# A change to a kernel

A Trainium2 kernel in Tile for eight cores. Each change is traced through the code before it is run; then its result is given, and at the end why.

## The inputs

From the reference program:

~~~python
kernel_name = 'mk_adaln_d1_jaxref_r4_8ba7d6'
~~~

The reference program's inputs, by name, type and shape, before any split over the cores:

~~~text
L0_attn_x: bfloat16 [1, 4096, 256]
L0_attn_Wq: bfloat16 [256, 256]
L0_attn_Wk: bfloat16 [256, 256]
L0_attn_Wv: bfloat16 [256, 256]
L0_attn_Wo: bfloat16 [256, 256]
L0_ffn_ln_scale: bfloat16 [256]
L0_ffn_ln_bias: bfloat16 [256]
L0_ffn_attn_w: bfloat16 [256, 256]
L0_ffn_attn_b: bfloat16 [256]
L0_ffn_gate_w: bfloat16 [8, 256]
L0_ffn_w1: bfloat16 [8, 256, 1024]
L0_ffn_b1: bfloat16 [8, 1024]
L0_ffn_w2: bfloat16 [8, 1024, 256]
L0_ffn_b2: bfloat16 [8, 256]
L0_ffn_next_w: bfloat16 [256, 256]
L0_ffn_next_b: bfloat16 [256]
L0_c: bfloat16 [1, 256]
L0_wmod: bfloat16 [256, 1536]
~~~

## The kernel

This version passes the check below.

~~~python
import numpy as np
import ml_dtypes
import concourse.bass as bass
from concourse import mybir
FP32 = mybir.dt.float32
BF16 = mybir.dt.bfloat16
ALU = mybir.AluOpType
ACT = mybir.ActivationFunctionType
ENG = mybir.EngineType
SHIFT = 45.0
SCALE = 0.25
S, D, H, HD = 4096, 256, 16, 16
def input_shard_spec():
    return {}
def _consts():
    bf = ml_dtypes.bfloat16
    inv = 1.0 / 10000.0 ** (np.arange(0, HD, 2, dtype=np.float64) / HD)
    ang = np.arange(S, dtype=np.float64)[:, None] * inv[None, :]
    cos = np.repeat(np.cos(ang), 2, axis=1).T
    sin = np.repeat(np.sin(ang), 2, axis=1).T
    ktab = np.tile(np.concatenate([cos, sin], 0), (4, 1)).astype(np.float32)
    qtab = np.zeros((8, 128, 2, 512), np.float32)
    for i in range(8):
        qtab[i, :, 0] = np.tile(cos[:, i::8], (8, 1))
        qtab[i, :, 1] = np.tile(sin[:, i::8], (8, 1))
    ident = np.eye(128, dtype=np.float32)
    pk = np.zeros((128, 256), np.float32)
    qa = np.zeros((128, 256), np.float32)
    qb = np.zeros((128, 256), np.float32)
    for g2 in range(2):
        for g in range(4):
            base = g2 * 64 + g * 16
            col = g2 * 128 + g * 32
            for d in range(16):
                pk[base + d, col + d] = 1
                pk[base + d, col + 16 + d] = 1
                qa[base + d, col + d] = 1
                qb[base + d, col + 16 + d] = 1
                if d % 2 == 0:
                    qb[base + d + 1, col + d] = -1
                    qa[base + d + 1, col + 16 + d] = 1
                else:
                    qb[base + d - 1, col + d] = 1
                    qa[base + d - 1, col + 16 + d] = -1
    perm = np.concatenate([pk, qa, qb, ident], 1).astype(bf)
    mA = np.zeros((8, 128, 128), np.float32)
    mI = np.zeros((128, 16), np.float32)
    p = np.arange(128)
    for g in range(4):
        mI[32 * g : 32 * g + 16] = np.eye(16)
        for i in range(8):
            for jj in range(16):
                mA[i, 32 * g + jj] = np.where(p > 8 * jj + i, -1e30, 0.0)
    ei = np.zeros((128, 2, 128), np.float32)
    for t2 in range(2):
        for e4 in range(4):
            ei[t2 * 4 + e4, t2, e4 * 32 : e4 * 32 + 32] = 1
    return ktab, qtab, perm, mA.astype(bf), mI.astype(bf), ei.astype(bf), ident
def _pack(segs):
    units, cur, room = [], [], 512
    for kt, lo, hi in segs:
        while lo < hi:
            n = min(room, hi - lo)
            cur.append((kt, lo, lo + n))
            lo += n
            room -= n
            if room == 0:
                units.append(cur)
                cur, room = [], 512
    if cur:
        units.append(cur)
    return units
UNITS_A = _pack([(kt, 16 * kt, 512) for kt in range(32)])
UNITS_B = _pack(
    [(kt, 16 * kt, 384) for kt in range(24)] + [(kt, max(384, 16 * kt), 512) for kt in range(32)]
)
def kernel(tc, ins, outs):
    nc = tc.nc
    out = outs[0]
    x = ins["L0_attn_x"][0]
    ktab, qtab, perm, mA, mI, ei, identf = _consts()
    ktab_d = nc.inline_tensor(ktab, name="ktab_c")
    qtab_d = nc.inline_tensor(qtab, name="qtab_c")
    perm_d = nc.inline_tensor(perm, name="perm_c")
    mA_d = nc.inline_tensor(mA, name="mask_a_c")
    mI_d = nc.inline_tensor(mI, name="mask_i_c")
    ei_d = nc.inline_tensor(ei, name="ei_c")
    idf_d = nc.inline_tensor(identf, name="identf_c")
    pid = nc.sync.partition_id()
    with (
        tc.sbuf_pool(name="const", bufs=1) as cp,
        tc.sbuf_pool(name="work", bufs=2) as wp,
        tc.sbuf_pool(name="pbuf", bufs=5) as pp,
        tc.psum_pool(name="ps_s", bufs=2) as ps_s,
        tc.psum_pool(name="ps_o", bufs=1) as ps_o,
        tc.psum_pool(name="ps_m", bufs=2) as ps_m,
        tc.manual_schedule(engines={ENG.PE, ENG.Activation, ENG.DVE}),
    ):
        early_cm = tc.sbuf_pool(name="early", bufs=1)
        ep = early_cm.__enter__()
        def psm(dt=FP32):
            return ps_m.tile([128, 512 if dt == FP32 else 1024], dt, name="m", tag="m")
        perm_t = cp.tile([128, 896], BF16, name="perm_t")
        ident = perm_t[:, 768:896]
        cT = cp.tile([128, 2], BF16, name="cT")
        wk_n = ep.tile([128, 2, 256], BF16, name="wk_n", tag="wkn")
        wq_n = ep.tile([128, 2, 256], BF16, name="wq_n", tag="wqn")
        wv_n = ep.tile([128, 2, 256], BF16, name="wv_n", tag="wvn")
        wmod = ep.tile([128, 2, 1536], BF16, name="wmod")
        x_own = cp.tile([128, 4, 256], BF16, name="x_own")
        xc = [None] * 8
        ct = [None] * 8
        qt_t = ep.tile([128, 2, 512], FP32, name="qt_t")
        mA_t = cp.tile([128, 128], BF16, name="mA_t")
        mI_t = cp.tile([128, 16], BF16, name="mI_t")
        ei_t = cp.tile([128, 2, 128], BF16, name="ei_t")
        idf = cp.tile([128, 128], FP32, name="idf")
        w1 = cp.tile([128, 8, 2, 1024], BF16, name="w1")
        b1p = cp.tile([128, 1024], BF16, name="b1p")
        b2p = cp.tile([128, 256], BF16, name="b2p")
        nbp = cp.tile([128, 256], BF16, name="nbp")
        one0 = cp.tile([128, 128], BF16, name="one0")
        lnsc = cp.tile([128, 2], BF16, name="lnsc")
        lnbi = cp.tile([128, 2], BF16, name="lnbi")
        attb = cp.tile([128, 2], BF16, name="attb")
        def ldw(t, name, eng):
            eng.dma_start(out=t[:], in_=ins[name].rearrange("(k p) d -> p k d", p=128))
        def ldx(c, eng=nc.sync):
            xc[c] = ep.tile([128, 4, 256], BF16, name=f"x{c}", tag="x", bufs=3)
            eng.dma_start(out=xc[c][:], in_=x[512 * c : 512 * c + 512, :].rearrange("(t p) d -> p t d", p=128))
        def ldct(c):
            ct[c] = ep.tile([128, 512], FP32, name=f"ct{c}", tag="ct", bufs=2)
            nc.sync.dma_start(out=ct[c][:], in_=ktab_d[:, 512 * c : 512 * c + 512])
        wm = ins["L0_wmod"].rearrange("(k p) d -> p k d", p=128)
        nc.sync.dma_start(
            out=x_own[:],
            in_=x.rearrange("(t p i) d -> i p t d", i=8, p=128)[bass.ds(pid, 1)].rearrange("i p t d -> p (i t) d"),
        )
        ldx(0, nc.scalar)
        ldw(wk_n, "L0_attn_Wk", nc.scalar)
        nc.sync.dma_start(out=perm_t[:], in_=perm_d[:, :])
        ldw(wq_n, "L0_attn_Wq", nc.scalar)
        nc.scalar.dma_start(out=cT[:], in_=ins["L0_c"][0, :].rearrange("(k p) -> p k", p=128))
        nc.scalar.dma_start(out=wmod[:, :, 0:512], in_=wm[:, :, 0:512])
        ldct(0)
        nc.sync.dma_start(out=qt_t[:], in_=qtab_d[bass.ds(pid, 1)].rearrange("i p a n -> p (i a) n"))
        ldw(wv_n, "L0_attn_Wv", nc.sync)
        nc.sync.dma_start(out=mA_t[:], in_=mA_d[bass.ds(pid, 1)].rearrange("i p n -> p (i n)"))
        nc.sync.dma_start(out=mI_t[:], in_=mI_d[:, :])
        ldx(1)
        ldct(1)
        ldx(2)
        def late_loads():
            nc.sync.dma_start(out=wmod[:, :, 512:1536], in_=wm[:, :, 512:1536])
            nc.sync.dma_start(out=idf[:], in_=idf_d[:, :])
            nc.sync.dma_start(out=ei_t[:], in_=ei_d[:, :, :])
            nc.sync.dma_start(out=b1p[0:8, :], in_=ins["L0_ffn_b1"][:, :])
            nc.sync.dma_start(out=b2p[0:8, :], in_=ins["L0_ffn_b2"][:, :])
            nc.sync.dma_start(out=nbp[0:1, :], in_=ins["L0_ffn_next_b"].rearrange("(o d) -> o d", o=1))
            for t, n in ((lnsc, "L0_ffn_ln_scale"), (lnbi, "L0_ffn_ln_bias"), (attb, "L0_ffn_attn_b")):
                nc.sync.dma_start(out=t[:], in_=ins[n].rearrange("(k p) -> p k", p=128))
        def load_w1():
            for e in range(8):
                nc.sync.dma_start(out=w1[:, e], in_=ins["L0_ffn_w1"][e].rearrange("(k p) h -> p k h", p=128))
        nhalf = cp.tile([128, 8], FP32, name="nhalf")
        nc.gpsimd.memset(nhalf[:], -0.5)
        zer = cp.tile([128, 128], BF16, name="zer")
        nc.gpsimd.memset(zer[:], 0.0)
        c32 = cp.tile([128, 2], FP32, name="c32")
        ex = cp.tile([128, 2], FP32, name="ex")
        sc = cp.tile([128, 2], BF16, name="sc")
        nc.gpsimd.tensor_copy(out=c32[:], in_=cT[:])
        nc.scalar.activation(out=ex[:], in_=c32[:], func=ACT.Exp, scale=-1.0)
        modc = cp.tile([128, 4], FP32, name="modc")
        def silu():
            nc.vector.tensor_scalar(out=ex[:], in0=ex[:], scalar1=1.0, scalar2=None, op0=ALU.add)
            nc.vector.reciprocal(out=ex[:], in_=ex[:])
            nc.vector.tensor_mul(sc[:], c32[:], ex[:])
        def mod_cols():
            mps = psm()
            for m in range(4):
                for k in range(2):
                    nc.tensor.matmul(
                        mps[:, m : m + 1], lhsT=wmod[:, k, 128 * m : 128 * m + 128], rhs=sc[:, k : k + 1],
                        start=(k == 0), stop=(k == 1),
                    )
            nc.scalar.copy(out=modc[:, 0:2], in_=mps[:, 0:2])
            nc.scalar.activation(out=modc[:, 2:4], in_=mps[:, 2:4], func=ACT.Identity, bias=1.0)
        WK = ep.tile([128, 2, 512], BF16, name="WK")
        WQA = ep.tile([128, 2, 512], BF16, name="WQA")
        WQB = ep.tile([128, 2, 512], BF16, name="WQB")
        WV = ep.tile([128, 2, 256], BF16, name="WV")
        def wprep(dst, src, po, n, banks):
            for dk in range(2):
                for hf in range(2):
                    nc.tensor.matmul(
                        banks[dk][:, hf * n : hf * n + n], lhsT=src[:, hf, 128 * dk : 128 * dk + 128],
                        rhs=perm_t[:, po : po + n], start=True, stop=True,
                    )
            for dk in range(2):
                nc.scalar.copy(out=dst[:, dk, :], in_=banks[dk][:, 0 : 2 * n])
        def sbanks():
            sp = ps_s.tile([128, 2, 512], FP32, name="sp", tag="sp")
            return [sp[:, 0, :], sp[:, 1, :]]
        def rstd(mv, nt, name, pool):
            ve = pool.tile([128, nt], FP32, name="ve_" + name, tag=f"ve{nt}")
            rs = pool.tile([128, nt], FP32, name="rs_" + name, tag=f"rs{nt}")
            nc.vector.tensor_scalar(out=ve[:], in0=mv[:, :, 1], scalar1=1e-5, scalar2=None, op0=ALU.add)
            nc.gpsimd.tensor_tensor(out=rs[:], in0=ve[:], in1=nhalf[:, 0:nt], op=ALU.pow)
            return rs
        Z = {}
        def normed(src, name, key):
            st = wp.tile([128, 4, 6], FP32, name="st_" + name, tag="st4")
            mv = wp.tile([128, 4, 2], FP32, name="mv_" + name, tag="mv4")
            for t in range(2):
                nc.vector.bn_stats(out=st[:, t, :], in_=src[:, t, :])
            yield
            for t in range(2, 4):
                nc.vector.bn_stats(out=st[:, t, :], in_=src[:, t, :])
            for t in range(4):
                nc.vector.bn_aggr(out=mv[:, t, :], in_=st[:, t, :])
            rs = rstd(mv, 4, name, wp)
            yield
            z = ep.tile([128, 4, 256], BF16, name="z_" + name, tag="z4", bufs=3)
            Z[key] = z
            for t in range(4):
                nc.vector.tensor_scalar(
                    out=z[:, t, :], in0=src[:, t, :], scalar1=mv[:, t, 0:1], scalar2=rs[:, t : t + 1],
                    op0=ALU.subtract, op1=ALU.mult,
                )
                if t % 2:
                    yield
        def step(g):
            if g is not None:
                next(g, None)
        hT = [ep.tile([128, 2, 512], BF16, name=f"hT{c}", tag=f"hT{c}") for c in range(8)]
        hTo = ep.tile([128, 2, 512], BF16, name="hTo")
        def transp(z, dst, act=False):
            ps = psm(BF16)
            for dk in range(2):
                for t in range(4):
                    nc.tensor.transpose(
                        ps[:, dk * 512 + t * 128 : dk * 512 + t * 128 + 128], z[:, t, 128 * dk : 128 * dk + 128], ident
                    )
            for dk in range(2):
                if act:
                    nc.scalar.activation(
                        out=dst[:, dk, :], in_=ps[:, dk * 512 : dk * 512 + 512], func=ACT.Identity,
                        scale=modc[:, 2 + dk : 3 + dk], bias=modc[:, dk : dk + 1],
                    )
                else:
                    nc.vector.tensor_scalar(
                        out=dst[:, dk, :], in0=ps[:, dk * 512 : dk * 512 + 512],
                        scalar1=modc[:, 2 + dk : 3 + dk], scalar2=modc[:, dk : dk + 1], op0=ALU.mult, op1=ALU.add,
                    )
        KT = [[cp.tile([128, 512], BF16, name=f"KT{G}_{c}", tag=f"KT{G}_{c}") for c in range(8)] for G in range(4)]
        QT = [cp.tile([128, 512], BF16, name=f"QT{G}", tag=f"QT{G}") for G in range(4)]
        VA = [cp.tile([128, 4, 16, 17], BF16, name=f"VA{c}", tag=f"VA{c}") for c in range(8)]
        def kproj(G, c):
            ps = psm()
            for dk in range(2):
                nc.tensor.matmul(
                    ps[:], lhsT=WK[:, dk, 128 * G : 128 * G + 128], rhs=hT[c][:, dk, :], start=(dk == 0), stop=(dk == 1)
                )
            nc.vector.tensor_tensor(out=KT[G][c][:], in0=ps[:], in1=ct[c][:], op=ALU.mult)
        def vproj(c, half):
            ps = psm()
            for tt in range(2):
                t = half * 2 + tt
                for dk in range(2):
                    nc.tensor.matmul(
                        ps[:, tt * 256 : tt * 256 + 256], lhsT=hT[c][:, dk, 128 * t : 128 * t + 128], rhs=WV[:, dk, :],
                        start=(dk == 0), stop=(dk == 1),
                    )
            nc.vector.tensor_copy(
                out=VA[c][:, 2 * half : 2 * half + 2, :, 0:16],
                in_=ps[:].rearrange("p (t h d) -> p t h d", t=2, h=16),
            )
        def qproj(G):
            pa, pb = psm(), psm()
            for w, ps in ((WQA, pa), (WQB, pb)):
                for dk in range(2):
                    nc.tensor.matmul(
                        ps[:], lhsT=w[:, dk, 128 * G : 128 * G + 128], rhs=hTo[:, dk, :], start=(dk == 0), stop=(dk == 1)
                    )
            ta = ep.tile([128, 512], FP32, name="ta", tag="ta")
            tb = ep.tile([128, 512], FP32, name="tb", tag="tb")
            nc.vector.tensor_tensor(out=ta[:], in0=pa[:], in1=qt_t[:, 0, :], op=ALU.mult)
            nc.vector.tensor_tensor(out=tb[:], in0=pb[:], in1=qt_t[:, 1, :], op=ALU.mult)
            nc.vector.tensor_tensor(out=QT[G][:], in0=ta[:], in1=tb[:], op=ALU.add)
        nc.gpsimd.memset(VA[0][:, :, :, 16:17], 1.0)
        n0, no = normed(xc[0], "x0", 0), normed(x_own, "own", "own")
        wprep(WQA, wq_n, 256, 256, sbanks())
        ob0 = [ps_o.tile([128, 512], FP32, name=f"wt{k}", tag=f"ot{k}") for k in range(2)]
        wprep(WQB, wq_n, 512, 256, ob0)
        step(no)
        step(no)
        step(n0)
        silu()
        step(no)
        step(no)
        step(n0)
        mod_cols()
        transp(Z["own"], hTo, act=True)
        wprep(WK, wk_n, 0, 256, sbanks())
        step(n0)
        step(n0)
        transp(Z[0], hT[0])
        qproj(0)
        kproj(0, 0)
        wprep(WV, wv_n, 768, 128, sbanks())
        kproj(1, 0)
        qproj(1)
        n1 = normed(xc[1], "x1", 1)
        step(n1)
        step(n1)
        for t in (b1p, b2p, nbp, one0):
            nc.gpsimd.memset(t[:], 0.0)
        nc.gpsimd.memset(one0[0:1, :], 1.0)
        for c in range(1, 8):
            nc.gpsimd.memset(VA[c][:, :, :, 16:17], 1.0)
        late_loads()
        GA = cp.tile([128, 256], FP32, name="GA")
        SB = cp.tile([128, 256], FP32, name="SB")
        CB1 = cp.tile([128, 256], FP32, name="CB1")
        GB = cp.tile([128, 256], FP32, name="GB")
        WOP = cp.tile([128, 2, 256], BF16, name="WOP")
        WA = cp.tile([128, 2, 256], BF16, name="WA")
        WN = cp.tile([128, 2, 256], BF16, name="WN")
        def bg_mod():
            scb = ep.tile([128, 2, 128], BF16, name="scb")
            nc.vector.tensor_copy(out=scb[:], in_=sc[:].unsqueeze(2).to_broadcast([128, 2, 128]))
            tmp = ep.tile([128, 2, 256], FP32, name="gtmp")
            for i, (d0, d1) in enumerate(((GA, SB), (CB1, GB))):
                ps = psm()
                for k in range(2):
                    nc.tensor.matmul(
                        ps[:], lhsT=scb[:, k, :], rhs=wmod[:, k, 512 + 512 * i : 1024 + 512 * i],
                        start=(k == 0), stop=(k == 1),
                    )
                for j, d in enumerate((d0, d1)):
                    src = ps[:, 256 * j : 256 * j + 256]
                    if d is SB:
                        nc.vector.tensor_copy(out=d[:], in_=src)
                    elif d is CB1:
                        nc.vector.tensor_scalar(out=d[:], in0=src, scalar1=1.0, scalar2=None, op0=ALU.add)
                    else:
                        nc.vector.tensor_scalar(
                            out=tmp[:, 0, :], in0=src, scalar1=0.0, scalar2=2.0, op0=ALU.is_ge, op1=ALU.mult
                        )
                        nc.vector.tensor_scalar(
                            out=tmp[:, 1, :], in0=src, scalar1=-1.0, scalar2=None, op0=ALU.mult
                        )
                        nc.vector.tensor_tensor(out=tmp[:, 1, :], in0=tmp[:, 1, :], in1=src, op=ALU.max)
                        nc.vector.tensor_scalar(
                            out=tmp[:, 1, :], in0=tmp[:, 1, :], scalar1=0.25, scalar2=None, op0=ALU.max
                        )
                        nc.vector.scalar_tensor_tensor(
                            out=d[:], in0=tmp[:, 0, :], scalar=-1.0, in1=tmp[:, 1, :], op0=ALU.add, op1=ALU.mult
                        )
                yield
        def bg_wt(dst, src, gain):
            ps = psm(BF16)
            for k in range(2):
                for hf in range(2):
                    nc.tensor.transpose(
                        ps[:, k * 256 + hf * 128 : k * 256 + hf * 128 + 128], src[:, hf, 128 * k : 128 * k + 128], ident
                    )
            for k in range(2):
                if gain is None:
                    nc.vector.tensor_copy(out=dst[:, k, :], in_=ps[:, 256 * k : 256 * k + 256])
                else:
                    nc.vector.tensor_tensor(out=dst[:, k, :], in0=ps[:, 256 * k : 256 * k + 256], in1=gain[:], op=ALU.mult)
            yield
        def bg_chunk(c, nx):
            transp(Z[c], hT[c])
            step(nx)
            yield
            kproj(0, c)
            step(nx)
            yield
            vproj(c, 0)
            step(nx)
            yield
            vproj(c, 1)
            step(nx)
            yield
            kproj(1, c)
            yield
        def bg_all():
            vproj(0, 0)
            step(n1)
            yield
            vproj(0, 1)
            step(n1)
            yield
            for c in range(1, 8):
                if c + 2 < 8:
                    ldx(c + 2)
                if c + 1 < 8:
                    ldct(c + 1)
                nx = normed(xc[c + 1], f"x{c + 1}", c + 1) if c + 1 < 8 else None
                yield from bg_chunk(c, nx)
            ldct(0)
            load_w1()
            for G in (2, 3):
                qproj(G)
                yield
                kproj(G, 0)
                yield
        def bg_b():
            wo_n = ep.tile([128, 2, 256], BF16, name="wo_n", tag="wkn")
            wa_n = ep.tile([128, 2, 256], BF16, name="wa_n", tag="wqn")
            wn_n = ep.tile([128, 2, 256], BF16, name="wn_n", tag="wvn")
            ldw(wo_n, "L0_attn_Wo", nc.sync)
            ldw(wa_n, "L0_ffn_attn_w", nc.sync)
            ldw(wn_n, "L0_ffn_next_w", nc.sync)
            for c in range(1, 8):
                if c == 1:
                    ldct(1)
                if c < 7:
                    ldct(c + 1)
                for G in (2, 3):
                    kproj(G, c)
                    yield
                if c == 3:
                    yield from bg_mod()
                    yield from bg_wt(WOP, wo_n, GA)
            yield from bg_wt(WA, wa_n, None)
            yield from bg_wt(WN, wn_n, None)
            early_cm.__exit__(None, None, None)
            late_cm = tc.sbuf_pool(name="late", bufs=1, reuse_waits="tile")
            lp = late_cm.__enter__()
            late.append(late_cm)
            late.append(lp)
            w2 = lp.tile([128, 8, 8, 256], BF16, name="w2")
            late.append(w2)
            for e in range(8):
                nc.sync.dma_start(out=w2[:, e], in_=ins["L0_ffn_w2"][e].rearrange("(k p) d -> p k d", p=128))
            ready.append(1)
        late = []
        ready = []
        OD = [cp.tile([128, 512], FP32, name=f"OD{G}", tag=f"OD{G}") for G in range(4)]
        bgq = []
        clock = [0]
        def add_bg(g):
            bgq.append([0, g])
        def bg():
            for ent in bgq:
                if ent[0] <= clock[0]:
                    try:
                        d = next(ent[1])
                        ent[0] = clock[0] + (d or 0)
                        return True
                    except StopIteration:
                        bgq.remove(ent)
                        return bg()
            return False
        def scores(unit, G, pr):
            sp = ps_s.tile([128, 2, 512], FP32, name="sp", tag="sp")
            off = 0
            offs = []
            for kt, lo, hi in unit:
                n = hi - lo
                c, kk = kt // 4, kt % 4
                diag = lo == 16 * kt
                for hh in range(2):
                    g = 2 * pr + hh
                    r = slice(32 * g, 32 * g + 32)
                    nc.tensor.matmul(
                        sp[:, hh, off : off + n], lhsT=KT[G][c][r, 128 * kk : 128 * kk + 128], rhs=QT[G][r, lo:hi],
                        start=True, stop=not diag, skip_group_check=True,
                    )
                if diag:
                    for hh in range(2):
                        g = 2 * pr + hh
                        r = slice(32 * g, 32 * g + 32)
                        nc.tensor.matmul(
                            sp[:, hh, off : off + 16], lhsT=mA_t[r, :], rhs=mI_t[r, :],
                            start=False, stop=True, skip_group_check=True,
                        )
                offs.append((kt, off, lo, hi))
                off += n
            pt = pp.tile([128, 2, 512], BF16, name="pt", tag="pt")
            nc.scalar.activation(out=pt[:, :, 0:off], in_=sp[:, :, 0:off], func=ACT.Exp, scale=SCALE, bias=-SHIFT)
            return (G, pr, offs, pt)
        def pv(ot, item):
            for n_i in range(len(item[0][2])):
                for G, pr, offs, pt in item:
                    kt, off, lo, hi = offs[n_i]
                    c, kk = kt // 4, kt % 4
                    for hh in range(2):
                        g = 2 * pr + hh
                        nc.tensor.matmul(
                            ot[G][32 * g : 32 * g + 17, lo:hi], lhsT=VA[c][:, kk, 4 * G + g, :],
                            rhs=pt[:, hh, off : off + hi - lo], start=False, stop=(kt == 31), skip_group_check=True,
                        )
        OT = {}
        pend = []
        def flush(hook):
            it = pend.pop(0)
            G = it[0][0]
            if G not in OT:
                OT[G] = ps_o.tile([128, 512], FP32, name=f"ot{G}", tag=f"ot{G % 2}")
                nc.tensor.matmul(
                    OT[G][:], lhsT=zer[:], rhs=KT[0][0][:], start=True, stop=False, skip_group_check=True
                )
            pv(OT, it)
            for kt, off, lo, hi in it[0][2]:
                if kt % 8 == 7 and lo // 128 == kt // 8:
                    t = kt // 8
                    nc.vector.tensor_copy(out=OD[G][:, 128 * t : 128 * t + 128], in_=OT[G][:, 128 * t : 128 * t + 128])
                    hook(G, t)
        def run_pass(units, groups, rate, hook, acc=0.0):
            for unit in units:
                for G in groups:
                    clock[0] += 1
                    a = scores(unit, G, 0)
                    if len(pend) >= 2:
                        flush(hook)
                    acc += rate / 2
                    if acc >= 1:
                        acc -= 1
                        bg()
                    b = scores(unit, G, 1)
                    acc += rate / 2
                    if acc >= 1:
                        acc -= 1
                        bg()
                    pend.append([a, b])
        add_bg(bg_all())
        run_pass(UNITS_A, (0, 1), 1.25, lambda G, t: None, acc=-0.5)
        add_bg(bg_b())
        X2 = [cp.tile([128, 256], FP32, name=f"X2_{t}", tag=f"X2_{t}") for t in range(4)]
        XA = [cp.tile([128, 2, 128], BF16, name=f"XA_{t}", tag=f"XA_{t}") for t in range(4)]
        def post(t, fast=False):
            pt = psm()
            for G in range(4):
                nc.tensor.transpose(pt[:, 128 * G : 128 * G + 128], OD[G][:, 128 * t : 128 * t + 128], idf[:])
            ov = pt[:].rearrange("p (h d) -> p h d", d=32)
            rec = wp.tile([128, 16], FP32, name="rec")
            nc.vector.reciprocal(out=rec[:], in_=ov[:, :, 16])
            on = wp.tile([128, 16, 16], BF16, name="on")
            nc.vector.tensor_tensor(
                out=on[:], in0=ov[:, :, 0:16], in1=rec[:].unsqueeze(2).to_broadcast([128, 16, 16]), op=ALU.mult
            )
            yield 2
            p2 = psm(BF16)
            onf = on[:].rearrange("p h d -> p (h d)")
            for k in range(2):
                nc.tensor.transpose(p2[:, 128 * k : 128 * k + 128], onf[:, 128 * k : 128 * k + 128], ident)
            onT = wp.tile([128, 256], BF16, name="onT")
            nc.vector.tensor_copy(out=onT[:], in_=p2[:, 0:256])
            yield 1
            p3 = psm()
            for k in range(2):
                nc.tensor.matmul(
                    p3[:, 0:256], lhsT=onT[:, 128 * k : 128 * k + 128], rhs=WOP[:, k, :], start=(k == 0), stop=(k == 1)
                )
            nc.vector.tensor_tensor(out=X2[t][:], in0=p3[:, 0:256], in1=x_own[:, t, :], op=ALU.add)
            st = wp.tile([128, 6], FP32, name="st1", tag="st1")
            mv = wp.tile([128, 1, 2], FP32, name="mv1", tag="mv1")
            nc.vector.bn_stats(out=st[:], in_=X2[t][:])
            nc.vector.bn_aggr(out=mv[:, 0, :], in_=st[:])
            rs = rstd(mv, 1, f"a{t}", wp)
            y = wp.tile([128, 256], FP32, name="y")
            nc.vector.scalar_tensor_tensor(
                out=y[:], in0=X2[t][:], scalar=mv[:, 0, 0:1], in1=CB1[:], op0=ALU.subtract, op1=ALU.mult
            )
            yield 1
            fl = wp.tile([128, 256], FP32, name="fl")
            nc.vector.scalar_tensor_tensor(
                out=fl[:], in0=y[:], scalar=rs[:, 0:1], in1=SB[:], op0=ALU.mult, op1=ALU.add
            )
            flb = wp.tile([128, 256], BF16, name="flb")
            if fast:
                nc.scalar.copy(out=flb[:], in_=fl[:])
            else:
                nc.gpsimd.tensor_copy(out=flb[:], in_=fl[:])
            st2 = wp.tile([128, 6], FP32, name="st2", tag="st1")
            mv2 = wp.tile([128, 1, 2], FP32, name="mv2", tag="mv1")
            nc.vector.bn_stats(out=st2[:], in_=fl[:])
            nc.vector.bn_aggr(out=mv2[:, 0, :], in_=st2[:])
            rs2 = rstd(mv2, 1, f"b{t}", wp)
            yield 1
            z2 = wp.tile([128, 256], BF16, name="z2")
            nc.vector.tensor_scalar(
                out=z2[:], in0=fl[:], scalar1=mv2[:, 0, 0:1], scalar2=rs2[:, 0:1], op0=ALU.subtract, op1=ALU.mult
            )
            yield 1
            p4 = psm(BF16)
            for k in range(2):
                nc.tensor.transpose(p4[:, 128 * k : 128 * k + 128], z2[:, 128 * k : 128 * k + 128], ident)
            zT = wp.tile([128, 2, 128], BF16, name="zT")
            for k in range(2):
                if fast and k == 0:
                    nc.scalar.activation(
                        out=zT[:, k, :], in_=p4[:, 128 * k : 128 * k + 128], func=ACT.Identity,
                        scale=lnsc32[:, k : k + 1], bias=lnbi32[:, k : k + 1],
                    )
                else:
                    nc.vector.tensor_scalar(
                        out=zT[:, k, :], in0=p4[:, 128 * k : 128 * k + 128],
                        scalar1=lnsc32[:, k : k + 1], scalar2=lnbi32[:, k : k + 1], op0=ALU.mult, op1=ALU.add,
                    )
            yield 1
            p5 = psm()
            for m in range(2):
                o = p5[:, 128 * m : 128 * m + 128]
                nc.tensor.matmul(o, lhsT=flb[:, 128 * m : 128 * m + 128], rhs=ident, start=True, stop=False)
                for k in range(2):
                    nc.tensor.matmul(o, lhsT=WA[:, k, 128 * m : 128 * m + 128], rhs=zT[:, k, :], start=False, stop=(k == 1))
            for m in range(2):
                if fast and m == 0:
                    nc.scalar.activation(
                        out=XA[t][:, m, :], in_=p5[:, 128 * m : 128 * m + 128], func=ACT.Identity,
                        bias=attb32[:, m : m + 1],
                    )
                else:
                    nc.vector.tensor_scalar(
                        out=XA[t][:, m, :], in0=p5[:, 128 * m : 128 * m + 128], scalar1=attb32[:, m : m + 1],
                        scalar2=None, op0=ALU.add,
                    )
            yield 1
        lnsc32 = cp.tile([128, 2], FP32, name="lnsc32")
        lnbi32 = cp.tile([128, 2], FP32, name="lnbi32")
        attb32 = cp.tile([128, 2], FP32, name="attb32")
        nc.gpsimd.tensor_copy(out=lnsc32[:], in_=lnsc[:])
        nc.gpsimd.tensor_copy(out=lnbi32[:], in_=lnbi[:])
        nc.gpsimd.tensor_copy(out=attb32[:], in_=attb[:])
        posts = []
        HP = [None] * 4
        def ffn1_mm(t, mh, o_all):
            e0 = 4 * (t % 2)
            for mm in range(4):
                m = mh * 4 + mm
                o = o_all[:, 128 * mm : 128 * mm + 128]
                nc.tensor.matmul(
                    o, lhsT=b1p[:, 128 * m : 128 * m + 128], rhs=ei_t[:, t % 2, :], start=True, stop=False,
                    skip_group_check=True,
                )
                for e in range(4):
                    for k in range(2):
                        nc.tensor.matmul(
                            o[:, 32 * e : 32 * e + 32], lhsT=w1[:, e0 + e, k, 128 * m : 128 * m + 128],
                            rhs=XA[t][:, k, 32 * e : 32 * e + 32], start=False, stop=(k == 1), skip_group_check=True,
                        )
        def pre_ffn(t):
            yield from post(t)
            while not ready:
                yield 1
            HP[t] = late[1].tile([128, 2, 512], FP32, name=f"HP{t}", tag=f"HP{t}")
            for mh in range(2):
                ps = psm()
                ffn1_mm(t, mh, ps)
                nc.vector.tensor_copy(out=HP[t][:, mh, :], in_=ps[:])
                yield 1
        def hook(G, t):
            if G == 3:
                if t < 3:
                    g = pre_ffn(t)
                    add_bg(g)
                else:
                    g = post(t, fast=True)
                posts.append(g)
        run_pass(UNITS_B, (2, 3), 2.0, hook)
        while pend:
            flush(hook)
        late_cm, lp, w2 = late
        obA = lp.tile([128, 512], BF16, name="obA")
        ob = [obA[:, 256 * t : 256 * t + 256] for t in range(2)]
        ob += [lp.tile([128, 256], BF16, name=f"ob{t}", tag=f"ob{t}")[:] for t in (2, 3)]
        evA = lp.tile([128, 8, 512], BF16, name="evA")
        ev2 = lp.tile([128, 8, 256], BF16, name="ev2")
        ev3 = lp.tile([128, 8, 256], BF16, name="ev3")
        slot = [0]
        def pst(dt=FP32):
            slot[0] += 1
            n = 512 if dt == FP32 else 1024
            if slot[0] % 2:
                return psm(dt)
            k = (slot[0] // 2) % 2
            return ps_o.tile([128, n], dt, name="ox", tag=f"ot{k}")
        def ffn(t):
            hg = lp.tile([128, 8, 128], BF16, name="hg", tag="hg", bufs=3)
            e0 = 4 * (t % 2)
            hv = hg[:].rearrange("p m n -> p (m n)")
            if HP[t] is not None:
                for mh in range(2):
                    nc.scalar.activation(out=hv[:, 512 * mh : 512 * mh + 512], in_=HP[t][:, mh, :], func=ACT.Gelu)
            else:
                ps = ps_s.tile([128, 2, 512], FP32, name="sp", tag="sp")
                for mh in range(2):
                    ffn1_mm(t, mh, ps[:, mh, :])
                    nc.scalar.activation(out=hv[:, 512 * mh : 512 * mh + 512], in_=ps[:, mh, :], func=ACT.Gelu)
            yield
            p6 = pst()
            nc.tensor.matmul(p6[:, 0:256], lhsT=ei_t[:, t % 2, :], rhs=b2p[:], start=True, stop=False, skip_group_check=True)
            for m in range(8):
                for e in range(4):
                    nc.tensor.matmul(
                        p6[32 * e : 32 * e + 32, 0:256], lhsT=hg[:, m, 32 * e : 32 * e + 32], rhs=w2[:, e0 + e, m, :],
                        start=False, stop=(m == 7), skip_group_check=True,
                    )
            eo = wp.tile([128, 256], BF16, name="eo")
            nc.vector.tensor_copy(out=eo[:], in_=p6[:, 0:256])
            yield
            p7 = pst(BF16)
            for k in range(2):
                nc.tensor.transpose(p7[:, 128 * k : 128 * k + 128], eo[:, 128 * k : 128 * k + 128], ident)
            eoT = wp.tile([128, 256], BF16, name="eoT")
            nc.vector.tensor_copy(out=eoT[:], in_=p7[:, 0:256])
            yield
            p8 = pst()
            nc.tensor.matmul(p8[:, 0:256], lhsT=one0[:], rhs=nbp[:], start=True, stop=False)
            for k in range(2):
                nc.tensor.matmul(
                    p8[:, 0:256], lhsT=eoT[:, 128 * k : 128 * k + 128], rhs=WN[:, k, :], start=False, stop=(k == 1)
                )
            ge = wp.tile([128, 256], FP32, name="ge")
            nc.scalar.activation(out=ge[:], in_=p8[:, 0:256], func=ACT.Gelu)
            nc.vector.tensor_tensor(out=ge[:], in0=ge[:], in1=GB[:], op=ALU.mult)
            nc.vector.tensor_tensor(out=ob[t], in0=ge[:], in1=X2[t][:], op=ALU.add)
            yield
        def gather(dst, src, rows):
            with tc.collective(replica_groups=[list(range(8))], shared_outs=[dst], sems=1) as cc:
                (recv,) = cc.sems
                inc = cc.remote_dma_broadcast_einops(dst, src, remote_sem=recv, repeat="R p f -> S p R f")
                cc.wait_inc(recv, inc, acquire=[dst])
            for t, e in rows:
                nc.sync.dma_start(out=out[0, 1024 * t : 1024 * t + 1024, :].rearrange("(p i) d -> p i d", i=8), in_=e)
        def drain(n):
            while bgq and n:
                clock[0] += 4
                bg()
                n -= 1
        p3 = posts[3]
        f = [ffn(t) for t in range(3)]
        next(p3)
        drain(1)
        next(p3)
        next(f[0])
        next(p3)
        next(f[1])
        drain(2)
        next(p3)
        drain(100)
        next(f[0])
        next(p3)
        next(f[1])
        next(f[0])
        next(p3)
        next(f[0])
        next(p3, None)
        next(f[2])
        f3 = ffn(3)
        next(f3)
        next(f[1])
        next(f[1])
        gather(evA[:], obA[:], [(t, evA[:, :, 256 * t : 256 * t + 256]) for t in range(2)])
        next(f[2])
        next(f3)
        next(f[2])
        next(f3)
        next(f[2])
        gather(ev2[:], ob[2], [(2, ev2[:])])
        next(f3)
        gather(ev3[:], ob[3], [(3, ev3[:])])
        late_cm.__exit__(None, None, None)
~~~

## The check

Each version is built for the chip and then run in the instruction-level simulator with its race detector on. The run must end, and the outputs must be finite and agree with the reference within bounds. A version can fail by a data race, a semaphore race, a deadlock, NaN or inf, wrong values, a read of memory that it has not written, or a refusal by the build. The simulator fills memory that was never written with NaN and refuses most reads of bytes that still belong to an earlier tile. Tile gives a tile its slot at its first write; tiles of one tag take their slots in the order in which the code first writes them, while other ready work may be reordered; a deadlock over slots is found when the kernel is built.

## Change 1, to the kernel above

~~~diff
--- before.py
+++ after.py
@@ -44,13 +44,15 @@
                     qa[base + d - 1, col + 16 + d] = -1
     perm = np.concatenate([pk, qa, qb, ident], 1).astype(bf)
     mA = np.zeros((8, 128, 128), np.float32)
-    mI = np.zeros((128, 16), np.float32)
+    mI = np.zeros((128, 18), np.float32)
     p = np.arange(128)
-    for g in range(4):
-        mI[32 * g : 32 * g + 16] = np.eye(16)
+    for h in range(2):
+        mI[64 * h : 64 * h + 16, 0:16] = np.eye(16)
+        mI[64 * h : 64 * h + 32, 16] = 1
+        mI[64 * h + 32 : 64 * h + 64, 17] = 1
         for i in range(8):
             for jj in range(16):
-                mA[i, 32 * g + jj] = np.where(p > 8 * jj + i, -1e30, 0.0)
+                mA[i, 64 * h + jj] = np.where(p > 8 * jj + i, -1e30, 0.0)
     ei = np.zeros((128, 2, 128), np.float32)
     for t2 in range(2):
         for e4 in range(4):
@@ -112,7 +114,7 @@
         ct = [None] * 8
         qt_t = ep.tile([128, 2, 512], FP32, name="qt_t")
         mA_t = cp.tile([128, 128], BF16, name="mA_t")
-        mI_t = cp.tile([128, 16], BF16, name="mI_t")
+        mI_t = cp.tile([128, 18], BF16, name="mI_t")
         ei_t = cp.tile([128, 2, 128], BF16, name="ei_t")
         idf = cp.tile([128, 128], FP32, name="idf")
         w1 = cp.tile([128, 8, 2, 1024], BF16, name="w1")
@@ -171,6 +173,8 @@
         sc = cp.tile([128, 2], BF16, name="sc")
         nc.gpsimd.tensor_copy(out=c32[:], in_=cT[:])
         nc.scalar.activation(out=ex[:], in_=c32[:], func=ACT.Exp, scale=-1.0)
+        par = cp.tile([128, 2], FP32, name="par")
+        nc.gpsimd.tensor_copy(out=par[:], in_=mI_t[:, 16:18])
         modc = cp.tile([128, 4], FP32, name="modc")
         def silu():
             nc.vector.tensor_scalar(out=ex[:], in0=ex[:], scalar1=1.0, scalar2=None, op0=ALU.add)
@@ -254,7 +258,7 @@
                         scalar1=modc[:, 2 + dk : 3 + dk], scalar2=modc[:, dk : dk + 1], op0=ALU.mult, op1=ALU.add,
                     )
         KT = [[cp.tile([128, 512], BF16, name=f"KT{G}_{c}", tag=f"KT{G}_{c}") for c in range(8)] for G in range(4)]
-        QT = [cp.tile([128, 512], BF16, name=f"QT{G}", tag=f"QT{G}") for G in range(4)]
+        QT = [cp.tile([128, 2, 512], BF16, name=f"QT{G}", tag=f"QT{G}") for G in range(4)]
         VA = [cp.tile([128, 4, 16, 17], BF16, name=f"VA{c}", tag=f"VA{c}") for c in range(8)]
         def kproj(G, c):
             ps = psm()
@@ -287,7 +291,12 @@
             tb = ep.tile([128, 512], FP32, name="tb", tag="tb")
             nc.vector.tensor_tensor(out=ta[:], in0=pa[:], in1=qt_t[:, 0, :], op=ALU.mult)
             nc.vector.tensor_tensor(out=tb[:], in0=pb[:], in1=qt_t[:, 1, :], op=ALU.mult)
-            nc.vector.tensor_tensor(out=QT[G][:], in0=ta[:], in1=tb[:], op=ALU.add)
+            tq = ep.tile([128, 512], BF16, name="tq", tag="tq")
+            nc.vector.tensor_tensor(out=tq[:], in0=ta[:], in1=tb[:], op=ALU.add)
+            for k in range(2):
+                nc.vector.tensor_scalar(
+                    out=QT[G][:, k, :], in0=tq[:], scalar1=par[:, k : k + 1], scalar2=None, op0=ALU.mult
+                )
         nc.gpsimd.memset(VA[0][:, :, :, 16:17], 1.0)
         n0, no = normed(xc[0], "x0", 0), normed(x_own, "own", "own")
         wprep(WQA, wq_n, 256, 256, sbanks())
@@ -422,12 +431,17 @@
                     ldct(c + 1)
                 for G in (2, 3):
                     kproj(G, c)
-                    yield
+                    yield 1
+                if c == 2:
+                    for _ in bg_mod():
+                        yield 1
                 if c == 3:
-                    yield from bg_mod()
-                    yield from bg_wt(WOP, wo_n, GA)
-            yield from bg_wt(WA, wa_n, None)
-            yield from bg_wt(WN, wn_n, None)
+                    for _ in bg_wt(WOP, wo_n, GA):
+                        yield 1
+            for _ in bg_wt(WA, wa_n, None):
+                yield 1
+            for _ in bg_wt(WN, wn_n, None):
+                yield 1
             early_cm.__exit__(None, None, None)
             late_cm = tc.sbuf_pool(name="late", bufs=1, reuse_waits="tile")
             lp = late_cm.__enter__()
@@ -465,18 +479,16 @@
                 c, kk = kt // 4, kt % 4
                 diag = lo == 16 * kt
                 for hh in range(2):
-                    g = 2 * pr + hh
-                    r = slice(32 * g, 32 * g + 32)
+                    r = slice(64 * hh, 64 * hh + 64)
                     nc.tensor.matmul(
-                        sp[:, hh, off : off + n], lhsT=KT[G][c][r, 128 * kk : 128 * kk + 128], rhs=QT[G][r, lo:hi],
+                        sp[:, hh, off : off + n], lhsT=KT[G][c][r, 128 * kk : 128 * kk + 128], rhs=QT[G][r, pr, lo:hi],
                         start=True, stop=not diag, skip_group_check=True,
                     )
                 if diag:
                     for hh in range(2):
-                        g = 2 * pr + hh
-                        r = slice(32 * g, 32 * g + 32)
+                        r = slice(64 * hh, 64 * hh + 64)
                         nc.tensor.matmul(
-                            sp[:, hh, off : off + 16], lhsT=mA_t[r, :], rhs=mI_t[r, :],
+                            sp[:, hh, off : off + 16], lhsT=mA_t[r, :], rhs=mI_t[r, 0:16],
                             start=False, stop=True, skip_group_check=True,
                         )
                 offs.append((kt, off, lo, hi))
@@ -490,7 +502,7 @@
                     kt, off, lo, hi = offs[n_i]
                     c, kk = kt // 4, kt % 4
                     for hh in range(2):
-                        g = 2 * pr + hh
+                        g = pr + 2 * hh
                         nc.tensor.matmul(
                             ot[G][32 * g : 32 * g + 17, lo:hi], lhsT=VA[c][:, kk, 4 * G + g, :],
                             rhs=pt[:, hh, off : off + hi - lo], start=False, stop=(kt == 31), skip_group_check=True,
@@ -511,7 +523,7 @@
                     t = kt // 8
                     nc.vector.tensor_copy(out=OD[G][:, 128 * t : 128 * t + 128], in_=OT[G][:, 128 * t : 128 * t + 128])
                     hook(G, t)
-        def run_pass(units, groups, rate, hook, acc=0.0):
+        def run_pass(units, groups, rate, hook, acc=0.0, slow=None):
             for unit in units:
                 for G in groups:
                     clock[0] += 1
@@ -521,16 +533,21 @@
                     acc += rate / 2
                     if acc >= 1:
                         acc -= 1
+                        if slow is None or next(slow, 0) == 0:
+                            bg()
+                    elif slow is not None:
                         bg()
                     b = scores(unit, G, 1)
                     acc += rate / 2
                     if acc >= 1:
                         acc -= 1
+                        if slow is None or next(slow, 0) == 0:
+                            bg()
+                    elif slow is not None:
                         bg()
                     pend.append([a, b])
         add_bg(bg_all())
         run_pass(UNITS_A, (0, 1), 1.25, lambda G, t: None, acc=-0.5)
-        add_bg(bg_b())
         X2 = [cp.tile([128, 256], FP32, name=f"X2_{t}", tag=f"X2_{t}") for t in range(4)]
         XA = [cp.tile([128, 2, 128], BF16, name=f"XA_{t}", tag=f"XA_{t}") for t in range(4)]
         def post(t, fast=False):
@@ -663,7 +680,10 @@
                 else:
                     g = post(t, fast=True)
                 posts.append(g)
-        run_pass(UNITS_B, (2, 3), 2.0, hook)
+        slow = bg_b()
+        run_pass(UNITS_B, (2, 3), 0.85, hook, slow=slow)
+        for _ in slow:
+            pass
         while pend:
             flush(hook)
         late_cm, lp, w2 = late
@@ -671,8 +691,6 @@
         ob = [obA[:, 256 * t : 256 * t + 256] for t in range(2)]
         ob += [lp.tile([128, 256], BF16, name=f"ob{t}", tag=f"ob{t}")[:] for t in (2, 3)]
         evA = lp.tile([128, 8, 512], BF16, name="evA")
-        ev2 = lp.tile([128, 8, 256], BF16, name="ev2")
-        ev3 = lp.tile([128, 8, 256], BF16, name="ev3")
         slot = [0]
         def pst(dt=FP32):
             slot[0] += 1
@@ -753,6 +771,8 @@
         next(f[0])
         next(p3, None)
         next(f[2])
+        ev2 = lp.tile([128, 8, 256], BF16, name="ev2", tag="HP2")
+        ev3 = lp.tile([128, 8, 256], BF16, name="ev3", tag="HP0")
         f3 = ffn(3)
         next(f3)
         next(f[1])
~~~

### Trace

1. The hunks, in order.
 - `mI` grows to 18 columns; the masks move to rows 64h; columns 16 and 17 hold parity flags.
 - `mI_t` follows in shape.
 - `par` [128,2] FP32 is copied from `mI_t[:, 16:18]` on gpsimd.
 - `QT` becomes [128,2,512].
 - `qproj` gains `tq` (early pool) and two multiplies by `par`.
 - `bg_b` yields 1 everywhere, and `bg_mod` moves from c == 3 to c == 2.
 - `scores` uses 64-row slices and `QT[G][r, pr, lo:hi]`; the mask rhs is `mI_t[r, 0:16]`.
 - `pv` takes `g = pr + 2 * hh`.
 - `run_pass` gets `slow`; `bg_b` leaves `bgq` and runs at rate 0.85, then is exhausted.
 - `ev2` and `ev3` take tags HP2 and HP0.

2. Does the packing still compute each head? `par` column 0 is 1 on rows 0-31 and 64-95, column 1 on rows 32-63 and 96-127. For hh=1, pr=0 the contraction is rows 64-127 with only rows 64-95 nonzero, so it is group 2, and `pv` gives 0 + 2 = 2. For hh=0, pr=1 it is group 1, and `pv` gives 1. The other half adds zero times a finite KT. The pairing is consistent.

3. Is the mask right? Rows 64hh to 64hh+15 hold the identity against `mA` rows 64h+jj; the other 48 rows of mA are zero. It adds into columns off..off+15, just written by the `start=True` matmul of the same hh. Each hh has its own bank of `sp`, so the row tiles at 0 and 64 write different banks, as the Trainium skill's PSUM page requires. Closed.

4. Who writes the new operands? `mI_t` is loaded by `mI_d[:, :]`, [128,18] on both sides, before the `par` copy. The copy is SBUF to SBUF, legal on gpsimd. `tq` is BF16 in SBUF, scaled by an FP32 per-partition scalar, legal on VectorE. Closed.

5. Does the space fit? With tiles rounded up to 32 bytes, const is 121824, work 14080, pbuf 10240: 146144 bytes. Early is 62976, for 209120 in all. Late is w2 32768 + HP 12288 + ob 2048 + evA 8192 + hg 6144 = 61440. The limit is about 208 KiB. Both phases fit, early by about 3700 bytes.

6. Do the reused tags hold? HP0-2 and ev2/ev3 are 4096 bytes each. HP0 is read by the first `next(f[0])` and HP2 by the first `next(f[2])`, both before the new `tile()` lines. The slot is taken at the gather's write, after release. `shared_outs=[dst]` covers the peers' permission to write, as it did for storage reused from the early pool. No fault is shown here.

7. Is `bg_all` finished before pass B? UNITS_A totals 8448 columns, 17 units, 68 half-steps. 68 × 0.625 − 0.5 = 42 calls. `bg_all` has 2 + 35 + 4 = 41 yields, so call 42 ends it. QT[2], QT[3] and KT[2..3][0] exist.

8. When does `slow` advance? Each half-step adds 0.425. Calls 1, 2, 3, 4 come at half-steps 3, 5, 8, 10; call 9 at 22, 10 at 24, 11 at 26, 12 at 29, 13 at 31, 14 at 33, 15 at 36, 16 at 38, 18 at 43, 19 at 45, 20 at 48. Content: calls 1-2 kproj c=1; 3-4 c=2; 5-6 `bg_mod`; 7-8 c=3; 9 WOP; 10-17 c=4..7; 18 WA; 19 WN; 20 sets `ready`.

9. Do the scores find their KT? Item i (2·unit + G − 2) issues its first scores before half-step 2i+1. Tile kt starts at column 384kt − 8kt(kt−1). kt=4: 1440, unit 2, item 4, half-step 9; calls 1-2 are done. kt=8: 2624, unit 5, item 10, half-step 21; 8 calls done, 4 needed. kt=12: 3552, unit 6, half-step 25; 10 done, 8 needed. kt=16: 4224, unit 8, half-step 33; 13 done, 11 needed. kt=20: 4640, unit 9, half-step 37; 15 done, 13 needed. Chunks 6 and 7 come in unit 15, far after call 17. This closes.

10. Do the posts find their weights? In the former code `bg_b` was first in `bgq` and yielded None, so it was always ready and no `pre_ffn` ran before it ended. Now `elif slow is not None: bg()` runs posts while `slow` is unfinished. kt=7 starts at 2352, in unit 4 (2048 to 2560), with lo = 112 and `lo // 128 == kt // 8`. Item 9 (G=3) is flushed during item 11, since `pend` always holds two. So `add_bg(pre_ffn(0))` happens just before half-step 23.

11. The trips of post(0), which need both a half-step without a slow call and `ent[0] <= clock[0]`:
 - Half-step 23, item 11: transposes of OD; `yield 2`, next at item 13.
 - 27, item 13: onT.
 - 29 is slow; 30, item 14: reads WOP (call 9, half-step 22) and CB1 (call 6). Written.
 - 31 is slow; 32, item 15: `fl`, SB written.
 - 33 is slow; 34, item 16: z2.
 - 35, item 17: zT; `lnsc32` and `lnbi32` are issued before the pass.
 - 36 is slow; 37, item 18: the p5 step.

12. The p5 step issues `lhsT=WA[:, k, 128 * m : 128 * m + 128]`. The only writer of WA is `bg_wt(WA, wa_n, None)`, in slow call 18 at half-step 43. Could the count be off? Seventeen yields precede it: 14 kproj, 2 mod, 1 WOP. Even with one call misplaced, call 18 cannot reach half-step 37, where only 15 calls are made. Dependencies follow the order in which the code issues accesses, so the later write cannot feed this read. WA is a const tile with no bytes written, and it has not even been given a slot.

13. Does `while not ready` protect it? That loop comes after `yield from post(t)`, so it guards only HP and the late pool, not WA. Nothing else orders the read.

14. Weighing. The packing, mask, space, tags and KT timing all hold. The read of WA ahead of its writer is fixed by the Python order and occurs on every schedule. The forecast is a refused read of memory that was never written, rather than NaN carried further; a refusal worded as a builder check is the lesser alternative.

Verdict before the run: it reads memory that it has not written, or goes out of bounds (chance of passing: 4 in 100).

### Result

The version read memory that it had not written, or went out of bounds.

~~~text
concourse.bass_interp.WorkerFailure: Worker process crashed during simulation: 1 (exit code 1), 2 (exit code 1), 3 (exit code 1), 4 (exit code 1), 5 (exit code 1), 6 (exit code 1), 7 (exit code 1), 8 (exit code 1)
Worker 1 raised RuntimeError: Attempt to read data for sbuf tensor WA_408 (id: 120) accessed memory that's uninitialized
(The other workers' errors are in this exception's `raised`, and on stderr.)
~~~

## Trying a fix

Step 12 found this fault: the message's uninitialized `WA_408` is the `WA` tile that `post(0)` reads at half-step 37, before slow call 18 at 43. The repair must place its writer ahead of that read. Behind `WOP` in the `c == 3` block, it becomes slow call 10.

~~~diff
--- before.py
+++ after.py
@@ -439,6 +439,6 @@
                     for _ in bg_wt(WOP, wo_n, GA):
                         yield 1
-            for _ in bg_wt(WA, wa_n, None):
-                yield 1
+                    for _ in bg_wt(WA, wa_n, None):
+                        yield 1
             for _ in bg_wt(WN, wn_n, None):
                 yield 1
~~~

`WA` is now issued at half-step 24 and first read at 37. The calls for chunks 4 to 7 slip by one: chunk 4 ends with call 12 at half-step 29, needed at 33; chunk 5 with call 14 at 33, needed at 37; chunk 7 with call 18 at 43, needed after 60. `WN` stays call 19, and its readers follow the pass. Space is unchanged. The main risk is a hidden fault in the reused `HP2` and `HP0` tags or in the final schedule. Chance of passing: 85 in 100.

The patched version passed the check.

The passing run confirms that writing `WA` behind `WOP` satisfies the read, and it met no fault in the reused `HP2` and `HP0` tags; the patched version was not run on a chip. The patch cures the fault and keeps the whole slowed schedule. It gives up one slow call of slack for the kproj work of chunks 4 to 7. Behind `bg_mod` in the `c == 2` block would serve too.

## Why change 1 failed

The deciding rule, that memory must be written before it is read, comes from the check. Before the change `bg_b` stood first in `bgq` and always yielded None, so it ended at half-step 20, ahead of any post. A chip (not run) would be harmed too: by the code's order the matmul takes whatever bytes that tile's memory holds, so `XA[0]` is wrong.

The trace in hindsight. The forecast was right. Steps 8, 11 and 12 decided it, and their counts hold.

Step 9 is false in "Chunks 6 and 7 come in unit 15": kt=24 starts at column 7872, in unit 15, but kt=28 starts at 8288, in unit 16. Its conclusion stands.

Step 12's remark that WA "has not even been given a slot" decided nothing: the build finished, and the simulator met the read of bytes never written.

The byte totals of step 5 recount exactly. The pass of the patched version, which keeps them, supports the head pairing, mask, `par`, space and HP tags in the simulator.

To carry over. When background work that prepares weights is slowed or taken out of a shared queue, count for each tile it writes the trip of that write against the first trip of every consumer that may now run between its steps; a readiness flag guards only what follows it.
